# Two-layer graph network: edge-softmax aggregation, graph attention, residuals and normalisation

A Trainium2 kernel in raw Bass, and a series of changes to it. Each change is traced through the code, then its result is given.

The kernel is written with explicit semaphores, one instruction stream per engine. In the first stage passes run over the edges in pairs of superchunks: the vector engine builds one-hot windows, the tensor engine sums edge features into PSUM, the vector engine adds those sums into `acc`, and the pool engine counts the edges of each node into `present`, which is a part of `O`. After `s_all1` the tensor engine folds `acc` and `present` per node block, and the pool and vector engines form the residual update and normalise each row. The pool engine clears `O` behind the fold, because the second stage uses `O` as its attention accumulator. That stage gathers rows by indirect DMA, scores and weighs them on the tensor engine, projects by `Wout` and normalises again.

## The inputs

The reference program's inputs, by name, type and shape:

~~~text
x: float32 [6250, 64]
src: int32 [200000]
dst: int32 [200000]
edge_attr3_2x64: float32 [200000, 2, 64]
L1_gnn_Wq: float32 [4, 64, 64]
L1_gnn_Wk: float32 [4, 64, 64]
L1_gnn_Wv: float32 [4, 64, 64]
L1_gnn_Wout: float32 [64, 64]
~~~

## The kernel

This version passes the check below. Parts that the changes do not touch are left out, as marked.

~~~python
from contextlib import ExitStack
import numpy as np
import concourse.bass as bass
from concourse import mybir
ALU = mybir.AluOpType
ACT = mybir.ActivationFunctionType
F32 = mybir.dt.float32
BF16 = mybir.dt.bfloat16
I32 = mybir.dt.int32
AX_X = mybir.AxisListType.X
P = 128
CPP = 4
CH = P * CPP
BETA, GAMMA = 0.2, 0.95
MASKED = -1.0e30
NO_MAX = 1.0e25
FMAX = 3.4028234663852886e38
def gnn_resnorm_kernel(nc, x, src, dst, edge, Wq, Wk, Wv, Wout, out):
    N, D = x.shape
    E = src.shape[0]
    H = Wq.shape[0]
    NB = -(-N // P)
    NPAD = NB * P
    GN = P // H // 2
    NG = NPAD // GN
    NW = NG // 2
    WPB = P // (2 * GN)
    HP = P // 2
    D2 = 2 * D
    EW = D2 + 1
    FULL = E // CH
    SJ = 2 * CPP
    SC = P * SJ
    NS = -(-E // SC)
    TAIL = (E - (NS - 1) * SC) // CPP
    S1 = 7
    UN = 28
    HEAD = UN
    RQ = 7
    W = 24
    QT = 32
    LANES = NB
    S2 = 8
    SB = 3
# ... lines 45 to 47 left out
    NCH = FULL + 1
    NC = -(-NCH // S2) * S2
    NBL = NC // S2
    EPAD = NC * CH
    TP_ = NC // CPP
    assert NS % UN == 0 and UN % S1 == 0 and UN % HB4 == 0 and NS % 2 == 0 and HEAD > 3 and HB4 * SJ * 2 * W + CH <= S2 * CPP * D and SJ * NB + 4 * W <= CH and UN % (4 * RQ) == 0 and 0 < TAIL <= P and (E - (NS - 1) * SC) % CPP == 0 and NC % CPP == 0
    assert NS * SC == EPAD and 2 * TP_ == NS and (NCH - H2) % U2 == 0 and NBL > SB and E - FULL * CH > 0 and (E - FULL * CH) % CPP == 0 and 2 * W <= D and TP_ % 16 == 2 and NS % 4 == 0
    UG = -(-NB // 4)
    assert NB % 4 == 1
    LAST = N - (NB - 1) * P
    ctx = ExitStack()
    with ctx:
        def sb(name, shape, dt=F32):
            return ctx.enter_context(nc.sbuf_tensor(name, shape, dt))
        def pb(name):
            return ctx.enter_context(nc.psum_tensor(name, [P, 512], F32))
        def sem(name):
            return ctx.enter_context(nc.semaphore(name))
        dst_turned = nc.dram_tensor("dst_turned", [EPAD], F32, kind="Internal").ap()
        codes_dram = nc.dram_tensor("codes_dram", [3, EPAD + 4 * SC], BF16, kind="Internal").ap()
        x1_dram = nc.dram_tensor("x1_dram", [NPAD, D], F32, kind="Internal").ap()
        visits_dram = nc.dram_tensor("visits_dram", [7 * NC], I32, kind="Internal").ap()
        big = sb("big", [P, (NW + 1) * P])
        AN = NPAD + 2 * W
# ... lines 72 to 75 left out
        RE = CPP * CH
# ... lines 77 to 84 left out
        U = big[0:D, :]
# ... lines 86 to 94 left out
        wide_i = sb("wide_i", [TP_, 2 * CPP], I32)
        visits = sb("visits", [1, 7 * NC + 4], I32)
        words = sb("words", [TP_, 4 * CPP], I32)
        wv = sb("wv", [P, H, D])
        wo = sb("wo", [P, D])
        A = sb("A", [P, H, D])
        present_w = sb("present_w", [P, NB])
        eps = sb("eps", [P, 1])
        O = sb("O", [P, (NW + 1) * D])
        l_st = sb("l_st", [P, NW + 1])
        nm_st = sb("nm_st", [P, NW + 1])
        present = O[:, 0:AN]
        o1 = AN
        rel_all = O[:, o1:o1 + (NS + 2) * SJ].rearrange("p (s j) -> p s j", j=SJ)
        rel = rel_all[:, 0:NS, :]
        o2 = o1 + (NS + 2) * SJ
        o3 = o2 + (NS + 2) * SJ // 2
        hi_col = O[:, o2:o3].bitcast(BF16).rearrange("p (s j) -> p s j", j=SJ)
        rows = [O[:, o3 + k * CH:o3 + (k + 1) * CH].bitcast(BF16) for k in range(RQ)]
        assert o3 + RQ * CH <= (NW + 1) * D
        HB = RE // 2
        row_a, row_b, sq_a, row_q = (O[0:TP_, k * HB:(k + 1) * HB].bitcast(BF16) for k in range(4))
        dst_raw = O[0:TP_, 4 * HB:4 * HB + RE].bitcast(I32)
        assert 4 * HB + RE <= AN
        XS = sb("XS", [P, S2 * CPP * D])
# ... lines 120 to 126 left out
        XT = [sb(f"XT{k}", [96, CH]) for k in range(2)] + [dst_bs[0:96, 0:CH].bitcast(F32)]
# ... lines 128 to 134 left out
        PTX = PmX
# ... lines 136 to 149 left out
        HH = SJ * LANES // 2
# ... lines 151 to 153 left out
        code_w = sb("code_w", [P, P], BF16)
        code_t = big[:, t1 + RE:t1 + RE + P]
        code_c = sb("code_c", [P, 4])
        code_i = sb("code_i", [P, 3], I32)
        lane_ids = dst_bs[:, 2 * CH:2 * CH + HH].bitcast(BF16)
        win_rel = sb("win_rel", [P, W])
        zm = [sb(f"zm{k}", [P, 2 * SJ]) for k in range(2)]
        hzp = [XS[:, k * SJ * 4 * W:(k + 1) * SJ * 4 * W].rearrange("p (j w) -> p j w", w=2 * W) for k in range(2)]
        relX = sb("relX", [P, SJ])
        part2 = dst_bs[:, 2 * CH + HH:2 * CH + HH + 8 * W].bitcast(F32)
        part1 = dst_bs[:, 2 * CH + HH + 8 * W:2 * CH + HH + 12 * W].bitcast(F32)
        assert HH + 12 * W <= CH
        ones = sb("ones", [P, 1])
        TB = 4
        GW = 4 * D
        TG = -(-NB // TB)
        TW = TB * D
        sum_e = [XS[:, k * GW:(k + 1) * GW] for k in range(2)]
        ratio = [XS[:, (2 + k) * GW:(3 + k) * GW] for k in range(3)]
        sum_q = [XS[:, (5 + k) * GW:(6 + k) * GW] for k in range(3)]
        sq1 = [Pm[:, k * GW:(k + 1) * GW] for k in range(2)]
        xt1 = [PT[:, k * GW:(k + 1) * GW] for k in range(2)]
        OT = [XS[:, k * 2 * CH:(k + 1) * 2 * CH] for k in range(2)]
        agg = [Pm[:, k * TW:(k + 1) * TW] for k in range(2)]
        aggT = [PT[:, k * TW:(k + 1) * TW] for k in range(2)]
# ... lines 179 to 181 left out
        psVX = ctx.enter_context(nc.psum_tensor("psVX", [P, 1024], F32))
# ... lines 183 to 192 left out
        psZ = (psV, psX)
        psG = (psM, psN)
        turn_banks = (psA, psS1, psV, psM)
        fold_a, fold_b = (psA, psS1), (psS, psT)
        u_turn, u_banks = (psX, psN), ((psV, psM), (psS1, psT))
        s_dstt, s_dsts, s_x, s_w, s_dall, s_sall, s_vst, s_vld, s_codes, s_coded = (
            sem(n) for n in ("dst_turned", "dst_stored", "x_loaded", "w_loaded", "dst_all_loaded", "src_all_loaded",
                             "visits_stored", "visits_loaded", "codes_made", "codes_stored"))
        s_const, s_init, dch, s_act = (sem(n) for n in ("constants", "initialised", "vector_chain", "act_stage"))
        s_rel, s_hii, s_hif, s_relT, s_hiT, s_relc, s_hic, s_cw, s_cwT, s_cwc, s_free = (
            sem(n) for n in ("rel_made", "hi_shifted", "hi_float", "rel_turned", "hi_turned", "rel_kept", "hi_kept",
                             "code_columns", "code_turned", "code_kept", "scratch_free"))
        s_acc0, s_pres0, s_tab = (sem(n) for n in ("acc_cleared", "present_cleared", "table_made"))
        ld1 = [sem(f"edges_loaded{k}") for k in range(S1)]
        lr1 = [sem(f"rows_loaded{k}") for k in range(RQ)]
        (b_done, oh_done, z_done, hi_done, sel_done, zm_done, hot_done, hz_done, seg_done, add_done, deg_read, deg_done,
         deg_t, summed, half_added) = (
            sem(n) for n in ("distances_done", "near_done", "lanes_done", "hi_hot_done", "picked_done", "zm_done", "hot_done",
                             "hz_done", "seg_done", "add_done", "deg_read", "deg_done", "deg_part", "deg_summed", "half_added"))
        s_max, s_pass, s_passd, s_passp, s_moved = (sem(n) for n in ("passes_known", "pass_over", "pass_summed", "pass_counted", "span_moved"))
        s_all1, s_fold, s_zero = (sem(n) for n in ("sums_complete", "folded", "state_zeroed"))
        g_e, g_q, g_ratio, g_prod, g_diff, g_mid, g_sq, g_var, g_dev, g_inv = (
            sem(n) for n in ("group_e_kept", "group_q_kept", "group_ratio", "group_product", "group_difference", "group_centred",
                             "group_squared", "group_variance", "group_deviation", "group_inverse"))
        s_wT, s_wTc, s_A, s_Ac = (sem(n) for n in ("wT", "wT_copied", "A_done", "A_copied"))
# ... lines 218 to 236 left out
        def xs(slot, c):
            return XS[:, (slot * CPP + c) * D:(slot * CPP + c + 1) * D]
        def four(g):
            return slice(4 * g, min(4 * g + 4, NB))
        def wide_of(g):
            return 4 * g, min(4, NB - 4 * g)
# ... lines 243 to 252 left out
                        to = U[:, (4 * u + i) * WPB * P:(4 * u + i + 1) * WPB * P].rearrange("f (w h n) -> f w h n", h=H, n=GN)
                        last = copy(to[:, :, 2 * hp + h, :], src_.rearrange("f (w n) -> f w n", n=GN))
            return last
        def blocks(g):
            return min(TB, NB - TB * g)
        def banks(g):
            return sum(-(-blocks(k) // 2) for k in range(g + 1))
        block = ctx.enter_context(nc.Block())
        @block.sync
        def _(sp):
            LR = E - (TP_ - 1) * RE
            TM = TP_ // 16 * 16
            def load_words(t, flat, done):
                sp.dma_start(t[0:TM, :], flat[0:TM * RE].rearrange("(a b) -> a b", b=RE)).then_inc(done, 16)
                for r in range(TM, TP_):
                    n = RE if r < TP_ - 1 else LR
                    sp.dma_start(t[r:r + 1, 0:n].rearrange("a (k e) -> a k e", k=16),
                                 flat[r * RE:r * RE + n].rearrange("(a k e) -> a k e", a=1, k=16)).then_inc(done, 16)
            sp.wait_ge(s_init, 1)
            load_words(src_raw, src, s_sall)
            load_words(dst_raw, dst, s_dall)
            sp.wait_ge(s_x, 16)
            sp.dma_start(x1v[:, 0:NB - 1, :], x[0:(NB - 1) * P, :].rearrange("(b p) d -> p b d", p=P)).then_inc(s_x, 16)
            sp.dma_start(x1v[0:LAST, NB - 1, :], x[(NB - 1) * P:N, :]).then_inc(s_x, 16)
            for t, w in ((wq, Wq), (wk, Wk), (wv[0:D], Wv)):
                sp.dma_start(t[:, :, :], w.rearrange("h f d -> f h d")).then_inc(s_w, 16)
            sp.dma_start(wo[0:D, :], Wout).then_inc(s_w, 16)
            sp.dma_start(wv[D:P, :, :], Wv.rearrange("h f d -> f h d")).then_inc(s_w, 16)
            sp.dma_start(wo[D:P, :], Wout).then_inc(s_w, 16)
            def put_codes(r, t, n):
                sp.wait_ge(s_codes, n)
                sp.dma_start(codes_dram[r, 0:TM * RE].rearrange("(p e) -> p e", e=RE), t[0:TM, :]).then_inc(s_coded, 16)
                for at, rows_ in ((TM * RE, t[TM:TP_, :]), (EPAD, t[0:2, :])):
                    sp.dma_start(codes_dram[r, at:at + 2 * RE].rearrange("(p k e) -> p k e", p=2, k=8), rows_.rearrange("p (k e) -> p k e", k=8)).then_inc(s_coded, 16)
            put_codes(1, row_a, 1)
            put_codes(2, row_b, 2)
            put_codes(0, row_q, 3)
            sp.wait_ge(s_vst, 1)
            sp.dma_start(visits_dram[0:NC].rearrange("(p k) -> p k", k=CPP), wide_i[:, CPP:2 * CPP]).then_inc(s_vst, 16)
            sp.dma_start(visits_dram[6 * NC:7 * NC].rearrange("(p k) -> p k", k=CPP), wide_i[:, 0:CPP]).then_inc(s_vst, 16)
            sp.dma_start(visits_dram[NC:5 * NC].rearrange("(p w) -> p w", w=4 * CPP), words[:, :]).then_inc(s_vst, 16)
            sp.dma_start(visits_dram[5 * NC:6 * NC].rearrange("(p k) -> p k", k=CPP), lohi_i[:, 11 * CPP:12 * CPP]).then_inc(s_vst, 16)
            sp.wait_ge(s_vst, 65)
            sp.dma_start(visits[0:1, 0:7 * NC], visits_dram.rearrange("(a n) -> a n", a=1)).then_inc(s_vld, 32)
            def load_rows(g, slot):
                for q in range(4):
                    sp.dma_start(rows[slot][q * QT:q * QT + 3, :].rearrange("r (u e) -> r u e", u=2),
                                 codes_dram[:, bass.ds(g * 4 * SC, 4 * SC)].rearrange("r (u q e) -> r u q e", u=2, q=4)[:, :, q, :]).then_inc(lr1[slot], 16)
            def load_edges(t, slot):
                if isinstance(t, int) and t == NS - 1:
                    sp.dma_start(e_sb[slot][0:TAIL, 0, :, :], tail_v).then_inc(ld1[slot], 16)
                else:
                    sp.dma_start(e_sb[slot][:, :, :, :], edge_v[bass.ds(t, 1)].rearrange("s p h c d -> (s p) h c d")).then_inc(ld1[slot], 16)
            over, segs, pairs = (sp.alloc_register(n) for n in ("pass_over", "seg_base", "pair_base"))
            sp.reg_mov(over, 1)
            sp.reg_mov(segs, 0)
            sp.reg_mov(pairs, 0)
            def load_step(t, k, i):
                seg0, pair0 = sp.snap(segs, min_val=0), sp.snap(pairs, min_val=0)
                if not (isinstance(t, int) and t < S1):
                    sp.wait_ge(seg_done, seg0 + (t - S1 + 4))
                load_edges(t, k % S1)
                g = (k + 11) // 4
# ... lines 316 to 322 left out
            with sp.Fori(0, sp.value_load(visits[0:1, 7 * NC:7 * NC + 1], min_val=1, max_val=300)):
                now = sp.snap(over, min_val=1)
                sp.reg_add(over, over, 1)
                sp.wait_ge(s_pass, now)
                for g in range(3):
                    load_rows(g, g % RQ)
# ... lines 329 to 338 left out
            def load_chunks(b):
                ids, n = idx2[b % SB].rearrange("p (k c) -> p k c", c=CPP), min(S2, FULL - b * S2)
                sp.dma_start(ids[:, 0:n, :], src[b * S2 * CH:(b * S2 + n) * CH].rearrange("(k p c) -> p k c", p=P, c=CPP)).then_inc(lx2[b % SB], 16)
                if b == NBL - 1:
                    sp.dma_start(ids[0:(E - FULL * CH) // CPP, n, :], src[FULL * CH:E].rearrange("(p c) -> p c", c=CPP)).then_inc(lx2[b % SB], 16)
                sp.dma_start(dst_b[b % SB], dst_turned[b * S2 * CH:(b + 1) * S2 * CH].rearrange("(a e) -> a e", a=1).broadcast_to([2 * GN, S2 * CH])).then_inc(ld2[b % SB], 16)
            sp.wait_ge(s_dstt, 1)
# ... lines 346 to 351 left out
            for g in range(UG):
                b0, nb = wide_of(g)
                sp.wait_ge(s_x1, g + 1)
                sp.dma_start(x1_dram[b0 * P:(b0 + nb) * P, :].rearrange("(b p) d -> p b d", p=P), x1v[:, b0:b0 + nb, :]).then_inc(s_x1d, 16)
            for b in range(SB, NBL):
                sp.wait_ge(upd, S2 * (b - SB + 1))
                load_chunks(b)
            for g in range(TG):
# ... lines 360 to 364 left out
                if full < nb:
                    sp.dma_start(out[(NB - 1) * P:N, :], tmpv[0:LAST, NB - 1, :]).then_inc(s_out, 16)
            sp.wait_ge(s_out, 16 * (TG + (1 if blocks(TG - 1) > 1 else 0)))
        @block.gpsimd
        def _(pool):
# ... lines 370 to 380 left out
            pool.iota(win_ids[D:96, :], [[GN, NG]], base=0, channel_multiplier=0,
                      allow_small_or_imprecise_dtypes=True).then_inc(s_const, 1)
            pool.wait_ge(s_const, 4)
            pool.iota(row_j[D:96, :], [[0, 2]], base=0, channel_multiplier=1,
                      allow_small_or_imprecise_dtypes=True).then_inc(s_const, 1)
            pool.wait_ge(s_const, 5)
            for t in Ubuf:
# ... lines 388 to 395 left out
            pool.wait_ge(s_const, 7)
            pool.memset(acc, 0.0).then_inc(s_acc0, 1)
            pool.memset(ones[:, :], 1.0)
            pool.wait_ge(s_coded, 144)
            pool.wait_ge(s_rel, 1)
            pool.memset(present, 0.0).then_inc(s_pres0, 1)
            lo_p = [pool.alloc_register(f"low{q}") for q in range(4)]
            pcc = pool.alloc_register("superchunk")
            ppc = pool.alloc_register("pair")
            pool.reg_mov(ppc, 1)
            over = pool.alloc_register("pass_over")
            pool.reg_mov(pcc, 1)
            pool.reg_mov(over, 1)
            def present_pair(t, k):
                buf = hzp[k // 2 % 2]
                hot4 = buf.rearrange("p (h j) w -> p h j w", h=4)
                h2 = part2.rearrange("p (h j w) -> p h j w", h=4, j=2)
                h1 = part1.rearrange("p (h w) -> p h w", h=4)
                vv, pp = pool.snap(pcc, min_val=1), pool.snap(ppc, min_val=1)
                nxt = pool.snap(vv + 1, min_val=1)
                pool.load(lo_p, visits[0:1, bass.ds(t * 2, 4)])
                spans = [present[:, bass.ds(pool.snap(r, min_val=0, max_val=AN - W), W)] for r in lo_p]
                pool.wait_ge(hot_done, pp)
                pool.wait_ge(zm_done, pp)
                pool.tensor_tensor(buf[:, :, W:2 * W], buf[:, :, 0:W], zm[k // 2 % 2][:, :].unsqueeze(2).broadcast_to([P, 2 * SJ, W]), ALU.mult).then_inc(hz_done, 1)
                pool.tensor_tensor(h2, hot4[:, :, 0:2, 0:W], hot4[:, :, 2:4, 0:W], ALU.add).then_inc(deg_read, 1)
                pool.wait_ge(deg_read, pp + 1)
                pool.wait_ge(deg_done, vv)
                pool.tensor_tensor(h1, h2[:, :, 0, :], h2[:, :, 1, :], ALU.add).then_inc(summed, 1)
                pool.wait_ge(summed, pp)
                pool.tensor_tensor(spans[0], spans[0], h1[:, 0, :], ALU.add).then_inc(deg_t, 1)
                pool.wait_ge(deg_t, vv)
                pool.tensor_tensor(spans[1], spans[1], h1[:, 1, :], ALU.add).then_inc(deg_done, 1)
                pool.wait_ge(deg_done, nxt)
                pool.tensor_tensor(spans[2], spans[2], h1[:, 2, :], ALU.add).then_inc(deg_t, 1)
                pool.wait_ge(deg_t, nxt)
                pool.tensor_tensor(spans[3], spans[3], h1[:, 3, :], ALU.add).then_inc(deg_done, 1)
                pool.reg_add(pcc, pcc, 2)
                pool.reg_add(ppc, ppc, 1)
            pool.wait_ge(s_init, 2)
            pool.wait_ge(s_max, 1)
            with pool.Fori(0, pool.value_load(visits[0:1, 7 * NC:7 * NC + 1], min_val=1, max_val=300)):
                now = pool.snap(over, min_val=1)
                pool.wait_ge(s_pass, now)
                pool.reg_add(over, over, 1)
                for t in range(0, HEAD, 2):
                    present_pair(t, t)
                if NS > HEAD:
                    with nc.Fori(0, (NS - HEAD) // UN, engines=(pool.engine,), hint_back_edge=True) as i:
                        for k in range(0, UN, 2):
                            present_pair(i * UN + (HEAD + k), HEAD + k)
                counted = pool.snap(pcc, min_val=1)
                pool.wait_ge(deg_done, counted)
                pool.sem_inc(s_passp, 1)
            pool.sem_inc(s_all1, 1)
            pool.wait_ge(s_all1, 2)
            pool.memset(O[:, NPAD:(NW + 1) * D], 0.0)
            def towards(g):
                b0, nb = wide_of(g)
                n = nb * D
                r, x_ = ratio[g % 3][:, 0:n], x1[:, b0 * D:b0 * D + n]
                pool.wait_ge(g_q, g + 1)
                last = pool.memset(O[:, b0 * P:(b0 + nb) * P], 0.0)
                if g == UG - 1:
                    last.then_inc(s_zero, 1)
                pool.tensor_tensor(r, r, sum_q[g % 3][:, 0:n], ALU.mult).then_inc(g_prod, 1)
                pool.wait_ge(g_prod, g + 1)
                pool.tensor_tensor(r, r, x_, ALU.subtract).then_inc(g_diff, 1)
                pool.wait_ge(g_diff, g + 1)
                r3 = r.rearrange("p (b d) -> p b d", d=D)
                pool.tensor_tensor(r3, r3, present_w[:, b0:b0 + nb].unsqueeze(2).broadcast_to([P, nb, D]), ALU.mult).then_inc(g_ratio, 1)
            def normalise(g):
                b0, nb = wide_of(g)
                x_ = x1v[:, b0:b0 + nb, :]
                pool.wait_ge(g_inv, g + 1)
                pool.tensor_tensor(x_, x_, stat[:, 3 * NB + b0:3 * NB + b0 + nb].unsqueeze(2).broadcast_to([P, nb, D]), ALU.mult).then_inc(s_x1, 1)
# ... lines 472 to 477 left out
            for c in range(NCH):
# ... lines 479 to 483 left out
                for j in range(CPP):
                    if j == CPP // 2 and c >= S2:
                        pool.wait_ge(s_done, c - S2 + 6)
                    pool.indirect_dma_start(xs(k, j), None, x1_dram,
                                            bass.IndirectOffsetOnAxis(ap=idx2[b % SB][:, k * CPP + j:k * CPP + j + 1], axis=0)).then_inc(xg[k], 16)
            for g in range(TG):
                if g == 0:
# ... lines 491 to 495 left out
        def _(dve):
            links = [0]
            def link(ins):
                links[0] += 1
                ins.then_inc(dch, 1)
                dve.wait_ge(dch, links[0])
            dve.memset(src_raw[(TP_ - 1) // 32 * 32:TP_, :], 0)
            dve.memset(dst_raw[(TP_ - 1) // 32 * 32:TP_, :], -1)
            dve.memset(code_c[:, 0:1], 1.0)
            link(dve.memset(x1v[:, NB - 1, :], 0.0))
            dve.sem_inc(s_init, 1)
            dve.sem_inc(s_x, 16)
            for s, n in ((z_done, 4), (sel_done, 1), (hz_done, 1), (half_added, 3), (add_done, 4), (seg_done, 3), (deg_read, 1), (deg_done, 1), (s_pass, 1)):
                dve.sem_inc(s, n)
            for ps in psG:
                dve.memset(ps[:, :], 0.0)
            dve.sem_inc(s_init, 1)
            def split(t, h=2):
                return t.rearrange("r (h p j) -> r h j p", h=2 * h, j=CPP)
            def lanes_first(t, h=2):
                return t.rearrange("r (h j p) -> r h j p", h=2 * h, j=CPP)
            dve.wait_ge(s_sall, 48)
            link(dve.tensor_scalar(lo_a, src_raw, 4, 7, ALU.logical_shift_right, ALU.bitwise_and))
            link(dve.tensor_scalar(lo_b, src_raw, 15, None, ALU.bitwise_and))
            link(dve.tensor_scalar(lanes_first(row_a), split(lo_a), -4.0, None, ALU.add))
# ... lines 521 to 528 left out
            dve.sem_inc(s_codes, 1)
            dve.wait_ge(s_dall, 48)
            link(dve.tensor_copy(dst_all, dst_raw))
            link(dve.tensor_scalar(dst_low, dst_all, 0.0, float(NPAD), ALU.is_lt, ALU.mult))
# ... lines 533 to 550 left out
            def col(k):
                return lohi_i[:, k * c4:(k + 1) * c4]
# ... lines 553 to 576 left out
            dve.sem_inc(s_cw, 1)
            dve.wait_ge(s_x, 48)
            zf, za, zb = (stat[:, k * NB:(k + 1) * NB] for k in range(3))
            link(dve.tensor_reduce(za, x1v[:, :, :], AX_X, ALU.max))
# ... lines 581 to 601 left out
            def add_sums(lo, ps, h):
                o = acc[:, :, bass.ds(lo, W)]
                return dve.tensor_tensor(o, o, ps[:, h * 2 * W:(h + 1) * 2 * W].rearrange("p (q w) -> p q w", q=2), ALU.add)
            def hots(t, q):
                r = rel_all[:, bass.ds(t, 2), :].rearrange("p s j -> p (s j)")
                dve.tensor_tensor(hzp[q][:, :, 0:W], win_rel[:, :].unsqueeze(1).broadcast_to([P, 2 * SJ, W]),
                                  r.unsqueeze(2).broadcast_to([P, 2 * SJ, W]), ALU.is_equal).then_inc(hot_done, 1)
            def hi_hots(t, q):
                hi = hi_col[:, bass.ds(t, 2), :].rearrange("p s j -> p (s j)")
                dve.tensor_tensor(hi_hot[q].rearrange("p (j w) -> p j w", w=LANES), lane_ids[:, 0:LANES].unsqueeze(1).broadcast_to([P, 2 * SJ, LANES]),
                                  hi.unsqueeze(2).broadcast_to([P, 2 * SJ, LANES]), ALU.is_equal).then_inc(hi_done, 1)
            def low(q, n):
                return dve.snap(lo_d[q][n], min_val=0, max_val=AN - W)
            def sums_pair(t, k):
# ... lines 616 to 620 left out
                if not first:
                    dve.load(lo_d[q], visits[0:1, bass.ds(t * 2 - 4, 4)])
                dve.wait_ge(z_done, vv + 5)
                dve.wait_ge(hi_done, pp)
                dve.tensor_tensor(picked, zpair, hi_hot[q].rearrange("p (s e) -> p s e", s=2), ALU.mult).then_inc(sel_done, 1)
                if not second:
                    dve.wait_ge(half_added, vv)
                    add_sums(low(1 - q, 3), psG[1], 1).then_inc(add_done, 1)
                dve.wait_ge(sel_done, pp + 1)
                dve.tensor_reduce(zm[q][:, :].rearrange("p (s j) -> p s j", s=2), picked.rearrange("p s (j w) -> p s j w", w=LANES), AX_X, ALU.add).then_inc(zm_done, 1)
                if not first:
                    dve.wait_ge(seg_done, v1)
                    dve.wait_ge(add_done, v1)
                    add_sums(low(q, 0), psG[0], 0).then_inc(half_added, 1)
                hi_hots(t + 2, 1 - q)
                if not first:
                    dve.wait_ge(half_added, v1)
                    add_sums(low(q, 1), psG[0], 1).then_inc(add_done, 1)
                dve.wait_ge(seg_done, v2)
                dve.wait_ge(deg_read, pp)
                hots(t + 2, 1 - q)
                if not first:
                    dve.wait_ge(add_done, v2)
                    add_sums(low(q, 2), psG[1], 0).then_inc(half_added, 1)
                dve.reg_add(tc, tc, 2)
                dve.reg_add(pc, pc, 1)
            def last_sums():
                v = [dve.snap(tc, min_val=1)]
                v += [dve.snap(v[0] + n, min_val=1) for n in (1, 2, 3)]
                dve.load(lo_d[0], visits[0:1, 2 * NS - 4:2 * NS])
                dve.wait_ge(half_added, v[0])
                add_sums(low(1, 3), psG[1], 1).then_inc(add_done, 1)
                for n in range(2):
                    dve.wait_ge(seg_done, v[n + 1])
                    dve.wait_ge(add_done, v[n + 1])
                    add_sums(low(0, 2 * n), psG[n], 0).then_inc(half_added, 1)
                    dve.wait_ge(half_added, v[n + 1])
                    add_sums(low(0, 2 * n + 1), psG[n], 1).then_inc(add_done, 1)
                dve.wait_ge(add_done, v[3])
            dve.wait_ge(s_vld, 32)
            fewest = visits[0:1, 7 * NC:7 * NC + 1]
# ... lines 662 to 664 left out
            dve.wait_ge(s_relc, 4)
            dve.wait_ge(s_acc0, 1)
            dve.wait_ge(s_hic, 4)
            dve.tensor_copy(hi_col[:, NS:NS + 2, :], hi_col[:, 0:2, :])
# ... lines 669 to 695 left out
            def take_sums(g):
                b0, nb = wide_of(g)
                n = nb * D
                dve.wait_ge(g_e, g + 1)
                dve.reciprocal(ratio[g % 3][:, 0:n], sum_e[g % 2][:, 0:n])
                dve.tensor_tensor(sum_q[g % 3][:, 0:n].rearrange("p (b d) -> p b d", d=D),
                                  fold_a[g % 2][:, 0:nb * P].rearrange("p (b e) -> p b e", e=P)[:, :, 0:D],
                                  sum_q[g % 3][:, 0:n].rearrange("p (b d) -> p b d", d=D), ALU.add)
                dve.tensor_scalar(present_w[:, b0:b0 + nb], fold_b[g % 2][:, GW:GW + nb], 0.5, 1.0 - BETA, ALU.is_gt, ALU.mult).then_inc(g_q, 1)
            def centre_first(g):
                b0, nb = wide_of(g)
                x_, xv_ = x1[:, b0 * D:(b0 + nb) * D], x1v[:, b0:b0 + nb, :]
                s_, m_ = stat[:, b0:b0 + nb], stat[:, NB + b0:NB + b0 + nb]
                dve.wait_ge(g_ratio, g + 1)
                link(dve.scalar_tensor_tensor(out=x_, in0=x_, scalar=2.0, in1=ratio[g % 3][:, 0:nb * D], op0=ALU.mult, op1=ALU.add))
                link(dve.tensor_reduce(s_, xv_, AX_X, ALU.add))
                link(dve.tensor_scalar(m_, s_, 1.0 / D, None, ALU.mult))
                dve.tensor_tensor(xv_, xv_, m_.unsqueeze(2).broadcast_to([P, nb, D]), ALU.subtract).then_inc(g_mid, 1)
            def spread_first(g):
                b0, nb = wide_of(g)
                s_, m_ = stat[:, b0:b0 + nb], stat[:, NB + b0:NB + b0 + nb]
                dve.wait_ge(g_sq, g + 1)
                link(dve.tensor_reduce(s_, sq1[g % 2][:, 0:nb * D].rearrange("p (b d) -> p b d", d=D), AX_X, ALU.add))
                dve.tensor_scalar(m_, s_, 1.0 / D, 1e-5, ALU.mult, ALU.add).then_inc(g_var, 1)
            def invert_first(g):
                b0, nb = wide_of(g)
                dve.wait_ge(g_dev, g + 1)
                dve.reciprocal(stat[:, 3 * NB + b0:3 * NB + b0 + nb], stat[:, 2 * NB + b0:2 * NB + b0 + nb]).then_inc(g_inv, 1)
# ... lines 724 to 739 left out
            HALVES = (slice(0, HP), slice(HP, P))
            def mask(t, J, ids, s):
                dve.tensor_scalar(t[D:96, :], dst_b[J // S2 % SB][:, J % S2 * CH:(J % S2 + 1) * CH], ids, None, ALU.not_equal).then_inc(s, 1)
            def update(cols, al, rs, ps, done):
                for half, cw in zip(HALVES, cols):
                    ls = l_st[half, bass.ds(cw, 1)]
                    dve.scalar_tensor_tensor(out=ls, in0=ls, scalar=al[half], in1=rs[half], op0=ALU.mult, op1=ALU.add)
                for half, cw in zip(HALVES, cols):
                    o = O[half, bass.ds(cw * D, D)]
                    last = dve.scalar_tensor_tensor(out=o, in0=o, scalar=al[half], in1=ps[half, :],
                                                    op0=ALU.mult, op1=ALU.add)
                last.then_inc(done, 1)
# ... lines 752 to 760 left out
            def columns(rs):
                return tuple(dve.snap(r, min_val=0, max_val=NW) for r in rs)
            def group_ids(r):
                return win_ids[D:96, bass.ds(dve.snap(r, min_val=0, max_val=NG - 1), 1)]
# ... lines 765 to 800 left out
                def on(lag):
                    return not isinstance(m, int) or 0 <= m - lag < NCH
# ... lines 803 to 851 left out
            def scale_O(g):
                w0, w1 = TB * WPB * g, TB * WPB * g + WPB * blocks(g)
                o = Ov[:, w0:w1, :]
                dve.tensor_tensor(o, o, l_st[:, w0:w1].unsqueeze(2).broadcast_to([P, w1 - w0, D]), ALU.mult).then_inc(s_on, 1)
            def fix_agg(g):
                n = blocks(g) * D
                dve.wait_ge(s_agc, 2 * g + 2)
                link(dve.tensor_tensor(eqm[:, 0:n], agg[g % 2][:, 0:n], agg[g % 2][:, 0:n], ALU.is_equal))
                dve.wait_ge(s_zero_agg, g + 1)
                link(dve.copy_predicated(aggT[g % 2][:, 0:n], eqm[:, 0:n], agg[g % 2][:, 0:n]))
                dve.tensor_scalar(aggT[g % 2][:, 0:n], aggT[g % 2][:, 0:n], -FMAX, FMAX, ALU.max, ALU.min).then_inc(s_fixed, 1)
            def of(g, k):
                return stat[:, k * NB + TB * g:k * NB + TB * g + blocks(g)]
# ... lines 865 to 874 left out
            def spread(g):
                dve.wait_ge(s_sq, g + 1)
                link(dve.tensor_reduce(of(g, 0), sqr[g % 2][:, 0:blocks(g) * D].rearrange("p (b d) -> p b d", d=D), AX_X, ALU.add))
                dve.tensor_scalar(of(g, 1), of(g, 0), 1.0 / D, 1e-5, ALU.mult, ALU.add).then_inc(s_var, 1)
            def finish_rows(g):
                b0, nb = TB * g, blocks(g)
                dve.wait_ge(s_dev, g + 1)
                link(dve.reciprocal(of(g, 0), of(g, 2)))
                dve.tensor_tensor(tmpv[:, b0:b0 + nb, :], x1v[:, b0:b0 + nb, :],
                                  of(g, 0).unsqueeze(2).broadcast_to([P, nb, D]), ALU.mult).then_inc(s_fin, 1)
# ... lines 885 to 898 left out
        def _(act):
# ... lines 900 to 907 left out
            def keep_columns(table, done, n):
                act.wait_ge(n, 1)
                tv = table.rearrange("p (r h) j -> p h j r", h=2)
                for b, ps in enumerate(turn_banks):
                    act.copy(tv[:, b // 2, 4 * (b % 2):4 * (b % 2) + 4, :],
                             ps[:, 0:4 * TP_].rearrange("p (j r) -> p j r", j=4)).then_inc(done, 1)
# ... lines 914 to 967 left out
            def keep_turned(u):
                nb = wide_of(u)[1]
                rows_, n = (P, nb // 2 * P) if nb > 1 else (D, P)
                act.wait_ge(s_xT, u + 1)
                if u > 1:
                    act.wait_ge(s_up, u - 1)
                act.copy(xt1[u % 2][0:rows_, 0:n], u_turn[u % 2][0:rows_, 0:n]).then_inc(s_xTc, 1)
# ... lines 975 to 988 left out
            def columns(rs):
                return tuple(act.snap(r, min_val=0, max_val=NW) for r in rs)
            def take_U(t, cols, s):
                even, odd = cols
                act.copy(t[0:D, 0:HP], U[:, bass.ds(even * P, HP)])
                act.copy(t[0:D, HP:P], U[:, bass.ds(odd * P + HP, HP)]).then_inc(s, 1)
            def take_rows(t, b):
                tv = t[0:D, :].rearrange("f (j i p) -> f i j p", j=CPP // 2, i=2)
                for i in range(2):
                    act.copy(tv[:, i, :, :], psXc[b][i * D:(i + 1) * D, 0:2 * P].rearrange("f (j p) -> f j p", p=P))
# ... lines 999 to 1015 left out
                def on(lag):
                    return not isinstance(m, int) or 0 <= m - lag < NCH
# ... lines 1018 to 1077 left out
        def _(pe):
# ... lines 1079 to 1087 left out
            last.then_inc(s_A, 1)
            def turn_columns(rows_, done):
                v = rows_.rearrange("r (h p j) -> r h j p", h=4, j=CPP)
                for b, ps in enumerate(turn_banks):
                    for j in range(4):
                        last = pe.transpose(ps[:, j * TP_:(j + 1) * TP_], v[:, b, j, :], ident[0:TP_, 0:TP_])
                last.then_inc(done, 1)
            pe.wait_ge(s_hif, 1)
            turn_columns(src_hi, s_hiT)
# ... lines 1097 to 1113 left out
            def distances(slot, part):
                for q in range(4):
                    r = slice(q * QT, q * QT + 3)
                    last = pe.matmul(psD[q // 2][q % 2][:, :], code_w[r, :], rows[slot][r, part * CH:(part + 1) * CH], start=True, stop=True)
                last.then_inc(b_done, 1)
            def lanes(k):
                for j in range(SJ):
                    for c in range(3):
                        last = pe.matmul(psZ[k % 2][:, j * LANES:(j + 1) * LANES], near[k % 4][:, j * P:(j + 1) * P], table3[:, c, :],
                                         start=(c == 0), stop=(c == 2))
                last.then_inc(z_done, 1)
            def sums_of(slot, buf, ps, done):
                for j in range(SJ):
                    h, c = j // CPP, j % CPP
                    for q in range(2):
                        n = (q + 1) * W
                        last = pe.matmul(ps[q * D:(q + 1) * D, h * 2 * W:h * 2 * W + n], e_sb[slot][:, h, c, q * D:(q + 1) * D],
                                         buf[:, j, 0:n], start=(c == 0), stop=(c == CPP - 1))
                last.then_inc(done, 1)
            def sums_step(k, vv, pp):
                loaded = pe.snap(edges_r, min_val=16)
                pe.wait_ge(hz_done, pp)
                pe.wait_ge(add_done, vv)
                pe.wait_ge(ld1[k % S1], loaded)
                sums_of(k % S1, hz[k % HB4], psG[k % 2], seg_done)
                if k % S1 == S1 - 1:
                    pe.reg_add(edges_r, edges_r, 16)
            def sums_pair(k, vv, pp):
                sums_step(k, vv, pp)
                sums_step(k + 1, pe.snap(vv + 1, min_val=1), pp)
            def rows_of(g):
                r = rows_r[1 if g % RQ else 0]
                loaded = pe.snap(r, min_val=64)
                pe.wait_ge(lr1[g % RQ], loaded)
                if g % RQ in (0, RQ - 1):
                    pe.reg_add(r, r, 64)
            def pair(t, k):
# ... lines 1151 to 1155 left out
                distances(u // 2 % RQ, u % 2)
                pe.wait_ge(sel_done, pp)
                lanes(k)
                lanes(k + 1)
# ... lines 1160 to 1165 left out
            pe.wait_ge(s_Ac, 1)
            pe.wait_ge(s_init, 2)
            pe.wait_ge(s_tab, 1)
            pe.wait_ge(s_max, 1)
            with pe.Fori(0, pe.value_load(visits[0:1, 7 * NC:7 * NC + 1], min_val=1, max_val=300)):
# ... lines 1171 to 1176 left out
                        for k in range(0, UN, 2):
                            pair(i * UN + (HEAD + k), HEAD + k)
                sums_pair(NS - 2, pe.snap(pc, min_val=1), pe.snap(ppc, min_val=1))
            pe.wait_ge(s_all1, 2)
            for g in range(UG):
                b0, nb = wide_of(g)
                if g > 1:
                    pe.wait_ge(g_q, g - 1)
                for b in range(nb):
                    n0 = (b0 + b) * P
                    pe.transpose(fold_a[g % 2][:, b * P:(b + 1) * P], acc[:, 0, n0:n0 + P], ident[:, :])
                    pe.matmul(fold_b[g % 2][:, b * D:(b + 1) * D], acc[:, 1, n0:n0 + P], ident[:, D:D2], start=True, stop=True)
                    last = pe.matmul(fold_b[g % 2][:, GW + b:GW + b + 1], present[:, n0:n0 + P], ones[:, :], start=True, stop=True)
                last.then_inc(s_fold, 1)
            def turn_nodes(u):
                b0, nb = wide_of(u)
                pe.wait_ge(s_x1, u + 1)
                if u > 1:
                    pe.wait_ge(s_xTc, u - 1)
                for j in range(-(-nb // 2)):
                    w = min(2, nb - 2 * j) * D
                    last = pe.transpose(u_turn[u % 2][0:w, j * P:(j + 1) * P], x1[:, (b0 + 2 * j) * D:(b0 + 2 * j) * D + w], ident[:, :])
                last.then_inc(s_xT, 1)
            def through_A(u):
                nb = wide_of(u)[1]
# ... lines 1202 to 1227 left out
            def turn_rows(k, b):
                for j in range(CPP // 2):
                    two = XS[:, (k * CPP + 2 * j) * D:(k * CPP + 2 * j + 2) * D]
                    last = pe.transpose(psXc[b][:, j * P:(j + 1) * P], two, ident[:, :])
                last.then_inc(tx_done, 1)
            def turn_probs(probs, ps, done):
                for j in range(CPP):
                    last = pe.transpose(ps[:, j * P:(j + 1) * P], probs[:, j * P:(j + 1) * P], ident[:, :])
                last.then_inc(done, 1)
            def weigh(k, pt, ps, done):
                for j in range(CPP):
                    last = pe.matmul(ps, pt[:, j * P:(j + 1) * P], xs(k, j), start=(j == 0), stop=(j == CPP - 1))
                last.then_inc(done, 1)
            def further_visits(J):
                with pe.If_ne(visits_r[J % 8], 1):
                    with pe.Fori(1, pe.snap(visits_r[J % 8], min_val=2, max_val=NW)):
                        xx = pe.snap(xv, min_val=1)
                        pe.wait_ge(x_mask, xx)
                        pe.wait_ge(x_u, xx)
                        pe.matmul(psA[:, :], Ubuf[2][:, :], XT[J % 3][:, :], start=True, stop=True).then_inc(x_s, 1)
                        pe.wait_ge(x_exp, xx)
                        pe.sem_inc(turn_steps, 1)
# ... lines 1250 to 1253 left out
            def attend(m, J, i):
                def on(lag):
                    return not isinstance(m, int) or 0 <= m - lag < NCH
# ... lines 1257 to 1271 left out
                if on(1):
                    pe.wait_ge(mask_done, vv)
                    pe.wait_ge(u_done, vv)
                    pe.matmul(psSc[1 - a][:, :], Ubuf[1 - a][:, :], XT[(J - 1) % 3][:, :], start=True, stop=True).then_inc(s_done, 1)
                if not isinstance(m, int):
                    pe.reg_add(cc, cc, 1)
# ... lines 1278 to 1306 left out
            def through_out(g):
                pe.wait_ge(s_fixed, g + 1)
                if g > 1:
                    pe.wait_ge(s_yc, g - 1)
                for b in range(blocks(g)):
                    for r in (slice(0, D), slice(D, P)):
                        last = pe.matmul(psY[g % 2][r, b * D:(b + 1) * D], aggT[g % 2][r, b * D:(b + 1) * D], wo[r, :], start=True, stop=True)
                last.then_inc(s_y, 1)
# ... lines 1315 to 1322 left out
_INS = ["x", "src", "dst", "edge_attr3_2x64", "L1_gnn_Wq", "L1_gnn_Wk", "L1_gnn_Wv", "L1_gnn_Wout"]
def kernel(**inputs):
# ... lines 1325 to 1328 left out
    for name in _INS:
        a = np.ascontiguousarray(inputs[name])
        arrays[f"in_{name}"] = a
        args.append(nc.dram_tensor(f"in_{name}", a.shape, mybir.dt.from_np(a.dtype), kind="ExternalInput").ap())
    out = nc.dram_tensor("out", inputs["x"].shape, F32, kind="ExternalOutput").ap()
# ... lines 1334 to 1337 left out
~~~

## The check

Each version is built for the chip and then run in the instruction-level simulator with its race detector on. The run must end, and the outputs must be finite and agree with the reference within bounds. A version can fail by a data race (a PSUM bank conflict among them), a semaphore race, a deadlock, NaN or inf, wrong values, a read of memory that it has not written, or a refusal by the build. The simulator fills memory that was never written with NaN and refuses most reads of bytes that still belong to an earlier tile.

## Change 1, to the kernel above

~~~diff
--- before.py
+++ after.py
@@ -104,6 +104,7 @@
         l_st = sb("l_st", [P, NW + 1])
         nm_st = sb("nm_st", [P, NW + 1])
         present = O[:, 0:AN]
+        present_h = [present.bitcast(BF16)[:, h * AN:(h + 1) * AN] for h in range(2)]
         o1 = AN
         rel_all = O[:, o1:o1 + (NS + 2) * SJ].rearrange("p (s j) -> p s j", j=SJ)
         rel = rel_all[:, 0:NS, :]
@@ -163,7 +164,7 @@
         part2 = dst_bs[:, 2 * CH + HH:2 * CH + HH + 8 * W].bitcast(F32)
         part1 = dst_bs[:, 2 * CH + HH + 8 * W:2 * CH + HH + 12 * W].bitcast(F32)
         assert HH + 12 * W <= CH
-        ones = sb("ones", [P, 1])
+        ones = sb("ones", [P, 1], BF16)
         TB = 4
         GW = 4 * D
         TG = -(-NB // TB)
@@ -413,22 +414,22 @@
                 h1 = part1.rearrange("p (h w) -> p h w", h=4)
                 vv, pp = pool.snap(pcc, min_val=1), pool.snap(ppc, min_val=1)
                 nxt = pool.snap(vv + 1, min_val=1)
-                pool.load(lo_p, visits[0:1, bass.ds(t * 2, 4)])
-                spans = [present[:, bass.ds(pool.snap(r, min_val=0, max_val=AN - W), W)] for r in lo_p]
                 pool.wait_ge(hot_done, pp)
                 pool.wait_ge(zm_done, pp)
                 pool.tensor_tensor(buf[:, :, W:2 * W], buf[:, :, 0:W], zm[k // 2 % 2][:, :].unsqueeze(2).broadcast_to([P, 2 * SJ, W]), ALU.mult).then_inc(hz_done, 1)
                 pool.tensor_tensor(h2, hot4[:, :, 0:2, 0:W], hot4[:, :, 2:4, 0:W], ALU.add).then_inc(deg_read, 1)
+                pool.load(lo_p, visits[0:1, bass.ds(t * 2, 4)])
+                spans = [present_h[n % 2][:, bass.ds(pool.snap(r, min_val=0, max_val=AN - W), W)] for n, r in enumerate(lo_p)]
                 pool.wait_ge(deg_read, pp + 1)
+                pool.tensor_tensor(h1, h2[:, :, 0, :], h2[:, :, 1, :], ALU.add).then_inc(summed, 1)
+                pool.wait_ge(deg_t, vv)
                 pool.wait_ge(deg_done, vv)
-                pool.tensor_tensor(h1, h2[:, :, 0, :], h2[:, :, 1, :], ALU.add).then_inc(summed, 1)
                 pool.wait_ge(summed, pp)
                 pool.tensor_tensor(spans[0], spans[0], h1[:, 0, :], ALU.add).then_inc(deg_t, 1)
-                pool.wait_ge(deg_t, vv)
                 pool.tensor_tensor(spans[1], spans[1], h1[:, 1, :], ALU.add).then_inc(deg_done, 1)
+                pool.wait_ge(deg_t, nxt)
+                pool.tensor_tensor(spans[2], spans[2], h1[:, 2, :], ALU.add).then_inc(deg_t, 1)
                 pool.wait_ge(deg_done, nxt)
-                pool.tensor_tensor(spans[2], spans[2], h1[:, 2, :], ALU.add).then_inc(deg_t, 1)
-                pool.wait_ge(deg_t, nxt)
                 pool.tensor_tensor(spans[3], spans[3], h1[:, 3, :], ALU.add).then_inc(deg_done, 1)
                 pool.reg_add(pcc, pcc, 2)
                 pool.reg_add(ppc, ppc, 1)
@@ -445,17 +446,20 @@
                         for k in range(0, UN, 2):
                             present_pair(i * UN + (HEAD + k), HEAD + k)
                 counted = pool.snap(pcc, min_val=1)
+                pool.wait_ge(deg_t, counted)
                 pool.wait_ge(deg_done, counted)
                 pool.sem_inc(s_passp, 1)
             pool.sem_inc(s_all1, 1)
             pool.wait_ge(s_all1, 2)
-            pool.memset(O[:, NPAD:(NW + 1) * D], 0.0)
+            pool.memset(O[:, NPAD // 2:AN // 2], 0.0)
+            pool.memset(O[:, AN // 2 + NPAD // 2:(NW + 1) * D], 0.0)
             def towards(g):
                 b0, nb = wide_of(g)
                 n = nb * D
                 r, x_ = ratio[g % 3][:, 0:n], x1[:, b0 * D:b0 * D + n]
                 pool.wait_ge(g_q, g + 1)
-                last = pool.memset(O[:, b0 * P:(b0 + nb) * P], 0.0)
+                for o in (0, AN // 2):
+                    last = pool.memset(O[:, o + b0 * HP:o + (b0 + nb) * HP], 0.0)
                 if g == UG - 1:
                     last.then_inc(s_zero, 1)
                 pool.tensor_tensor(r, r, sum_q[g % 3][:, 0:n], ALU.mult).then_inc(g_prod, 1)
@@ -505,7 +509,7 @@
             link(dve.memset(x1v[:, NB - 1, :], 0.0))
             dve.sem_inc(s_init, 1)
             dve.sem_inc(s_x, 16)
-            for s, n in ((z_done, 4), (sel_done, 1), (hz_done, 1), (half_added, 3), (add_done, 4), (seg_done, 3), (deg_read, 1), (deg_done, 1), (s_pass, 1)):
+            for s, n in ((z_done, 4), (sel_done, 1), (hz_done, 1), (half_added, 3), (add_done, 4), (seg_done, 3), (deg_read, 1), (deg_t, 1), (deg_done, 1), (s_pass, 1)):
                 dve.sem_inc(s, n)
             for ps in psG:
                 dve.memset(ps[:, :], 0.0)
@@ -1186,7 +1190,8 @@
                     n0 = (b0 + b) * P
                     pe.transpose(fold_a[g % 2][:, b * P:(b + 1) * P], acc[:, 0, n0:n0 + P], ident[:, :])
                     pe.matmul(fold_b[g % 2][:, b * D:(b + 1) * D], acc[:, 1, n0:n0 + P], ident[:, D:D2], start=True, stop=True)
-                    last = pe.matmul(fold_b[g % 2][:, GW + b:GW + b + 1], present[:, n0:n0 + P], ones[:, :], start=True, stop=True)
+                    for h in range(2):
+                        last = pe.matmul(fold_b[g % 2][:, GW + b:GW + b + 1], present_h[h][:, n0:n0 + P], ones[:, :], start=(h == 0), stop=(h == 1))
                 last.then_inc(s_fold, 1)
             def turn_nodes(u):
                 b0, nb = wide_of(u)
~~~

The change stores `present` as two BF16 halves, `present_h`, gives alternate spans to them under `deg_t` and `deg_done`, and adds both in the fold. Two things are to be checked: whether `h1` in `part1` is rewritten only after the previous pair's span adds have read it, and whether the memsets of `O` clear each part of both halves only after the fold has read it.

`deg_read` starts at 1 and gains one per pair from the add that writes `h2`, so `pool.wait_ge(deg_read, pp + 1)` waits for this pair's own `h2` add. By the Trainium skill's page "GPSIMD Engine Reference" each Q7 core begins an instruction after finishing its share of the one before, and an instruction completes when all eight cores are done. Every core has then finished the previous pair's `spans[3]` add, so the old `h1` is read before it is rewritten. `deg_t` and `deg_done` start at 1 and gain two per pair, which meets `vv`, `nxt` and `counted`.

The asserts fix `NB` at 49: `NPAD` is 6272, `AN` is 6320. The fold reads columns below 6272, which are words 0 to 3135 and 3160 to 6295 of `O`. The first memsets take 3136 to 3159 and 6296 on. In `towards(g)` the two memsets cover exactly group g's words in each half, behind `g_q`, which `take_sums(g)` raises by reading the `fold_b` columns both matmuls wrote. `ones` is BF16 like both halves, a BF16 count that rounds still passes `ALU.is_gt` against 0.5, and no matmul with `start=True` stands between the two that sum the halves.

Verdict: it passes the check.

Result: the version passed the check.

## Change 2, to the kernel above

~~~diff
--- before.py
+++ after.py
@@ -202,7 +202,8 @@
         s_rel, s_hii, s_hif, s_relT, s_hiT, s_relc, s_hic, s_cw, s_cwT, s_cwc, s_free = (
             sem(n) for n in ("rel_made", "hi_shifted", "hi_float", "rel_turned", "hi_turned", "rel_kept", "hi_kept",
                              "code_columns", "code_turned", "code_kept", "scratch_free"))
-        s_acc0, s_pres0, s_tab = (sem(n) for n in ("acc_cleared", "present_cleared", "table_made"))
+        s_acc0, s_pres0, s_tab, s_zcol, s_wst, s_wld = (
+            sem(n) for n in ("acc_cleared", "present_cleared", "table_made", "zero_column", "words_stored", "words_loaded"))
         ld1 = [sem(f"edges_loaded{k}") for k in range(S1)]
         lr1 = [sem(f"rows_loaded{k}") for k in range(RQ)]
         (b_done, oh_done, z_done, hi_done, sel_done, zm_done, hot_done, hz_done, seg_done, add_done, deg_read, deg_done,
@@ -262,23 +263,27 @@
         def _(sp):
             LR = E - (TP_ - 1) * RE
             TM = TP_ // 16 * 16
-            def load_words(t, flat, done):
+            def load_most(t, flat, done):
                 sp.dma_start(t[0:TM, :], flat[0:TM * RE].rearrange("(a b) -> a b", b=RE)).then_inc(done, 16)
+            def load_rest(t, flat, done):
                 for r in range(TM, TP_):
                     n = RE if r < TP_ - 1 else LR
                     sp.dma_start(t[r:r + 1, 0:n].rearrange("a (k e) -> a k e", k=16),
                                  flat[r * RE:r * RE + n].rearrange("(a k e) -> a k e", a=1, k=16)).then_inc(done, 16)
+            load_most(src_raw, src, s_sall)
+            load_most(dst_raw, dst, s_dall)
             sp.wait_ge(s_init, 1)
-            load_words(src_raw, src, s_sall)
-            load_words(dst_raw, dst, s_dall)
-            sp.wait_ge(s_x, 16)
-            sp.dma_start(x1v[:, 0:NB - 1, :], x[0:(NB - 1) * P, :].rearrange("(b p) d -> p b d", p=P)).then_inc(s_x, 16)
-            sp.dma_start(x1v[0:LAST, NB - 1, :], x[(NB - 1) * P:N, :]).then_inc(s_x, 16)
+            load_rest(src_raw, src, s_sall)
+            sp.wait_ge(s_init, 2)
+            load_rest(dst_raw, dst, s_dall)
             for t, w in ((wq, Wq), (wk, Wk), (wv[0:D], Wv)):
                 sp.dma_start(t[:, :, :], w.rearrange("h f d -> f h d")).then_inc(s_w, 16)
             sp.dma_start(wo[0:D, :], Wout).then_inc(s_w, 16)
             sp.dma_start(wv[D:P, :, :], Wv.rearrange("h f d -> f h d")).then_inc(s_w, 16)
             sp.dma_start(wo[D:P, :], Wout).then_inc(s_w, 16)
+            sp.wait_ge(s_x, 16)
+            sp.dma_start(x1v[:, 0:NB - 1, :], x[0:(NB - 1) * P, :].rearrange("(b p) d -> p b d", p=P)).then_inc(s_x, 16)
+            sp.dma_start(x1v[0:LAST, NB - 1, :], x[(NB - 1) * P:N, :]).then_inc(s_x, 16)
             def put_codes(r, t, n):
                 sp.wait_ge(s_codes, n)
                 sp.dma_start(codes_dram[r, 0:TM * RE].rearrange("(p e) -> p e", e=RE), t[0:TM, :]).then_inc(s_coded, 16)
~~~

The change issues the first `TM` rows of `src_raw` and `dst_raw` before any wait, holds the remaining rows for `s_init`, loads the weights before `x`, and declares three semaphores. Two things are to be checked: whether the vector engine's early memsets leave rows `0:TM` of both buffers untouched, and whether each `load_rest` starts only after the memset of the rows it writes has finished.

The asserts and the limit of 128 partitions fix `NS` at 196 and `TP_` at 98, so `TM` is 96 and `(TP_ - 1) // 32 * 32` is 96 too. The vector engine's memsets of `src_raw` and `dst_raw` cover rows 96 and 97 only, and `load_most` writes rows 0 to 95. The early DMAs and the memsets share no byte.

Both memsets precede `link(dve.memset(x1v[:, NB - 1, :], 0.0))`, whose completion the engine awaits before the first `dve.sem_inc(s_init, 1)`. The vector queue is strict FIFO, as the Trainium skill's page "PSUM — Partial Sum Buffer" states, so both have finished by then; the kernel above already loads these rows behind the first increment. `load_rest(src_raw, src, s_sall)` waits for 1 and `load_rest(dst_raw, dst, s_dall)` for 2, which comes later in the same stream.

The vector engine gives both increments ahead of `dve.wait_ge(s_sall, 48)`, so nothing closes a circle. Each buffer still gets 16 + 2 * 16 = 48, the full count its reader asks for. `s_x` receives its 16 before `s_init` reaches 2, and the two moved `x` DMAs still bring it to 48.

Verdict: it passes the check.

Result: the version passed the check.

## Change 3, on top of change 1

~~~diff
--- before.py
+++ after.py
@@ -446,7 +446,6 @@
                         for k in range(0, UN, 2):
                             present_pair(i * UN + (HEAD + k), HEAD + k)
                 counted = pool.snap(pcc, min_val=1)
-                pool.wait_ge(deg_t, counted)
                 pool.wait_ge(deg_done, counted)
                 pool.sem_inc(s_passp, 1)
             pool.sem_inc(s_all1, 1)
~~~

The change removes the pool engine's wait on `deg_t` for `counted` at the end of each pass and keeps the one on `deg_done`. Two things are to be checked: whether the last `spans[2]` add into `present_h[0]` is ordered before the fold's read of it, and whether the first pair of a following pass starts its adds only after the earlier adds into the same half.

The last pair of a pass issues its `spans[2]` add and then its `spans[3]` add, which raises `deg_done`. `deg_done` starts at 1 and gains two per pair; with `NS` at 196 a pass has 98 pairs, and `counted` is 197 after the first. `pool.wait_ge(deg_done, counted)` therefore waits for the very last `spans[3]` add. The Trainium skill's page "GPSIMD Engine Reference" has each core begin an instruction after its share of the one before, and completion needs all eight cores. When `spans[3]` is complete, `spans[2]` has written `present_h[0]` on every partition. `pool.sem_inc(s_passp, 1)` and `pool.sem_inc(s_all1, 1)` follow, and the fold stands behind `pe.wait_ge(s_all1, 2)`.

`pcc` and the semaphores run on across passes without a reset. The first pair of a second pass has `vv` 197 and itself executes `pool.wait_ge(deg_t, vv)` and `pool.wait_ge(deg_done, vv)` before `spans[0]`. `deg_t` also starts at 1 and stands at 197 only when the 98th `spans[2]` add is complete, so both halves are free of earlier adds.

Verdict: it passes the check.

Result: the version passed the check.
